# A change to a kernel

A Trainium2 kernel in raw Bass. Each change is traced through the code before it is run; then its result is given, and at the end why.

## The inputs

The reference program's inputs, by name, type and shape:

~~~text
x: float32 [4, 256, 256]
itok_BxS_13_99985: int32 [4, 256]
ctx_2048: float32 [4, 256, 256]
L0_ffn_Wg: float32 [8, 256]
L0_ffn_W1: float32 [8, 176, 256]
L0_ffn_W2: float32 [8, 176, 256]
L0_ffn_W3: float32 [8, 256, 176]
~~~

## The kernel

This version passes the check below.

~~~python
from contextlib import ExitStack
import concourse.bass as bass
from concourse import mybir
from concourse.alu_op_type import AluOpType as ALU
F32 = mybir.dt.float32
F32R = mybir.dt.float32r
I32 = mybir.dt.int32
U32 = mybir.dt.uint32
ACT = mybir.ActivationFunctionType
P = 128
TOKENS, D = 1024, 256
TILES = TOKENS // P
HALF_TILES = TILES // 2
HALF = HALF_TILES * P
KD = D // P
VOCAB, EXPERTS1, FF1 = 12500, 4, 256
EXPERTS2, FF2 = 8, 176
CHUNKS = (EXPERTS1 * FF1 // P, EXPERTS2 * FF2 // P)
ROWS = (P // EXPERTS1, P // EXPERTS2)
UP_COLS = (KD * P, 2 * KD * P)
PIECE = tuple(n + D for n in UP_COLS)
EPS = 1e-5
PER_EXPERT = VOCAB // EXPERTS1
LAG = 3
BUFFERS = 3
RING = 5
WARM = 12
STEPS = [(b, h, c) for b in range(2) for h in range(2) for c in range(CHUNKS[b])]
FIRST = {(b, h): STEPS.index((b, h, 0)) for b in range(2) for h in range(2)}
LAST = {(b, h): FIRST[b, h] + CHUNKS[b] - 1 for b in range(2) for h in range(2)}
NSTEPS = len(STEPS)
WAYS = ((0, 1), (1, 0), (1, 1))
WAY_START = {(0, 1): 0, (1, 0): LAST[0, 0] + 1, (1, 1): LAST[0, 1] + 1}
STAGES = {
    "sum": (None, 1, 2),
    "statistics": (None, 2, 3),
    "inverse_deviation": (1, 3, 5),
    "normalise": (None, 3, 4),
    "transpose_tokens": ((5, 0), (6, 0), (6, 1)),
    "tokens_hi": (5, 5, 6),
    "tokens_lo": (6, 5, 5),
    "scores": (None, (7, 0), (7, 0)),
    "score_rows": (None, 7, 7),
    "transpose_scores": (None, (7, 1), (7, 1)),
    "best_two": (None, 7, 8),
    "tanh": (None, 7, 8),
    "softmax": (None, 7, 8),
    "transpose_gates": ((3, 0), (8, 1), (10, 1)),
    "gates_out": (2, 7, 9),
}
FIRST_PIECES = 4
SPLIT_AT = {c - 3: (0, c) for c in range(FIRST_PIECES, CHUNKS[0])}
SPLIT_AT |= {(6, 8, 10, 14)[c]: (1, c) for c in range(4)}
SPLIT_AT |= {FIRST[1, 0] + c - 5: (1, c) for c in range(4, CHUNKS[1])}
VECTOR_LO = ((0, 0), (0, 5), (0, 6), (0, 7))
ROUTER_STEP = 6
def due(stage, q, slot=None):
    found = []
    for way, at in zip(WAYS, STAGES[stage]):
        if at is not None and at == ((q - WAY_START[way]) if slot is None else (q - WAY_START[way], slot)):
            found.append(way)
    return found
C_IDENT, C_IOTA = 0, P
CONSTS = P + EXPERTS2
def ffn_moe(nc, x, token_ids, weights1, weights2, router, consts, out):
    x_v = x.rearrange("(p t) d -> p t d", t=TILES)
    out_v = out.rearrange("(p t) d -> p t d", t=TILES)
    ctx = ExitStack()
    with ctx:
        def sb(name, shape, dt=F32):
            return ctx.enter_context(nc.sbuf_tensor(name, shape, dt))
        def sem(name):
            return ctx.enter_context(nc.semaphore(name))
        x_sb = sb("x_sb", [P, TILES, D])
        x2_sb = sb("x2_sb", [P, TILES, D])
        norm = sb("norm", [P, HALF_TILES, D])
        out_sb = x_sb
        ids_sb = sb("ids_sb", [P, TILES], I32)
        consts_sb = sb("consts_sb", [P, CONSTS])
        router_raw = sb("router_raw", [P, KD, EXPERTS2])
        router_hl = sb("router_hl", [P, KD, 2, EXPERTS2], F32R)
        raw = sb("raw", [P, RING, PIECE[1]])
        warm_sb = sb("warm_sb", [P, HALF], mybir.dt.bfloat16)
        w_hi = (sb("w_hi1", [P, CHUNKS[0], PIECE[0]], F32R), sb("w_hi2", [P, CHUNKS[1], PIECE[1]], F32R))
        w_lo = (sb("w_lo1", [P, CHUNKS[0], PIECE[0]], F32R), sb("w_lo2", [P, CHUNKS[1], PIECE[1]], F32R))
        hT_hi = sb("hT_hi", [P, 2, KD, HALF], F32R)
        hT_lo = sb("hT_lo", [P, 2, KD, HALF], F32R)
        gate = sb("gate", [P, 2, HALF])
        gate_rows = sb("gate_rows", [P, TILES, P])
        silu = sb("silu", [P, BUFFERS, HALF])
        gated = sb("gated", [P, BUFFERS, HALF])
        act = sb("act", [P, BUFFERS, HALF])
        act_hi = sb("act_hi", [P, BUFFERS, HALF], F32R)
        act_lo = sb("act_lo", [P, BUFFERS, HALF], F32R)
        reached = sb("reached", [P, EXPERTS1 + 1, TILES])
        one_hot = sb("one_hot", [P, EXPERTS1, TILES])
        stats = sb("stats", [P, TILES, 6])
        mv = sb("mv", [P, TILES, 2])
        var = sb("var", [P, TILES])
        rstd = sb("rstd", [P, TILES])
        minus_half = sb("minus_half", [P, TILES])
        score_part = sb("score_part", [P, HALF_TILES, EXPERTS2])
        score = sb("score", [P, HALF_TILES, EXPERTS2])
        top = sb("top", [P, HALF_TILES, 8])
        top_i = sb("top_i", [P, HALF_TILES, 8], U32)
        score_rows = sb("score_rows", [2 * EXPERTS2, HALF])
        gap = sb("gap", [P, HALF_TILES])
        th = sb("th", [P, HALF_TILES])
        prob = sb("prob", [P, 2, HALF_TILES])
        pick = sb("pick", [P, 2, HALF_TILES, EXPERTS2])
        w_tok = sb("w_tok", [P, HALF_TILES, EXPERTS2])
        z = [ctx.enter_context(nc.psum_tensor(f"z{i}", [P, HALF], F32)) for i in range(4)]
        y = [[ctx.enter_context(nc.psum_tensor(f"y{h}{i}", [P, 2 * D], F32)) for i in range(2)] for h in range(2)]
        x_in = [sem(f"x_in{i}") for i in range(TILES // 2)]
        ids_in, consts_in, router_in = sem("ids_in"), sem("consts_in"), sem("router_in")
        w_in = [[sem(f"w_in{b}_{c}") for c in range(CHUNKS[b])] for b in range(2)]
        w_hi_done, w_lo_pool, w_lo_vector = sem("w_hi_done"), sem("w_lo_pool"), sem("w_lo_vector")
        router_hi_done, router_lo_done = sem("router_hi_done"), sem("router_lo_done")
        reached_done, one_hot_done, gate_rows_done = sem("reached_done"), sem("one_hot_done"), sem("gate_rows_done")
        gate_T, gate_done = sem("gate_T"), sem("gate_done")
        var_done, rstd_done = sem("var_done"), sem("rstd_done")
        norm_done, norm_T = sem("norm_done"), sem("norm_T")
        hT_hi_done, hT_lo_done = sem("hT_hi_done"), sem("hT_lo_done")
        scored, score_rows_done, scores_T = sem("scored"), sem("score_rows_done"), sem("scores_T")
        gap_done, th_done = sem("gap_done"), sem("th_done")
        up_done, silu_done, gated_done, act_done = sem("up_done"), sem("silu_done"), sem("gated_done"), sem("act_done")
        act_hi_done, act_lo_done = sem("act_hi_done"), sem("act_lo_done")
        down_done, last_first_bank = sem("down_done"), sem("last_first_bank")
        warm_in, x2_done, out_ready, stored = sem("warm_in"), sem("x2_done"), sem("out_ready"), sem("stored")
        vector_chain = sem("vector_chain")
        block = ctx.enter_context(nc.Block())
        ident = consts_sb[:, C_IDENT:C_IDENT + P]
        iota = consts_sb[:, C_IOTA:C_IOTA + EXPERTS2]
        def piece_no(b, c):
            return b * CHUNKS[0] + c + 1
        def wait_lo(engine, b, c):
            vector = [p for p in VECTOR_LO if p <= (b, c)]
            if (b, c) in VECTOR_LO:
                engine.wait_ge(w_lo_vector, len(vector))
            else:
                engine.wait_ge(w_lo_pool, piece_no(b, c) - len(vector))
        def raw_piece(b, c):
            return raw[:, (piece_no(b, c) - 1) % RING, 0:PIECE[b]]
        def ln_no(b, h):
            return 2 * b + h
        LN_PARTS = ((0, range(0, 2)), (0, range(2, 4)), (1, range(4, 8)), (2, range(0, 4)), (3, range(4, 8)))
        def ln_part_no(n, t):
            return [i for i, (m, tiles) in enumerate(LN_PARTS) if m == n and t in tiles][0] + 1
        def gate_bank(b, h):
            return y[1][h] if b == 0 else y[h][0]
        def z_banks(q):
            return [z[q % 4]] if STEPS[q][0] == 0 else z[2 * (q % 2):2 * (q % 2) + 2]
        def tiles_of(h):
            return range(h * HALF_TILES, (h + 1) * HALF_TILES)
        @block.sync
        def _(sp):
            def load_piece(b, c):
                if piece_no(b, c) > RING:
                    n = piece_no(b, c) - RING - 1
                    wait_lo(sp, *((0, n) if n < CHUNKS[0] else (1, n - CHUNKS[0])))
                sp.dma_start(raw_piece(b, c), (weights1, weights2)[b][:, c, :]).then_inc(w_in[b][c], 16)
            def load_x(i):
                sp.dma_start(x_sb[:, 2 * i:2 * i + 2, :], x_v[:, 2 * i:2 * i + 2, :]).then_inc(x_in[i], 16)
            load_x(0)
            load_x(1)
            sp.dma_start(consts_sb[:], consts).then_inc(consts_in, 16)
            for c in range(3):
                load_piece(0, c)
            load_x(2)
            load_x(3)
            for c in range(3, CHUNKS[0]):
                load_piece(0, c)
            sp.dma_start(router_raw[:], router).then_inc(router_in, 16)
            for c in range(CHUNKS[1]):
                load_piece(1, c)
            for pair in range(TILES // 2):
                sp.wait_ge(out_ready, pair + 1)
                tiles = slice(2 * pair, 2 * pair + 2)
                sp.dma_start(out_v[:, tiles, :], out_sb[:, tiles, :]).then_inc(stored, 16)
            sp.wait_ge(stored, 16 * (TILES // 2))
        @block.gpsimd
        def _(pool):
            def weight_lo(b, c):
                pool.wait_ge(w_hi_done, piece_no(b, c))
                nc.gpsimd.tensor_tensor(w_lo[b][:, c, :], raw_piece(b, c), w_hi[b][:, c, :].bitcast(F32),
                                        ALU.subtract).then_inc(w_lo_pool, 1)
            def inverse_deviation(b, h):
                for part, (n, tiles) in enumerate(LN_PARTS):
                    if n == ln_no(b, h):
                        pool.wait_ge(var_done, part + 1)
                        cols = slice(tiles.start, tiles.stop)
                        nc.gpsimd.tensor_tensor(rstd[:, cols], var[:, cols], minus_half[:, cols], ALU.pow)\
                            .then_inc(rstd_done, 1)
            nc.gpsimd.memset(minus_half[:], -0.5).then_inc(reached_done, 1)
            nc.gpsimd.memset(reached[:, 0, :], 1.0).then_inc(reached_done, 1)
            nc.gpsimd.memset(reached[:, EXPERTS1, :], 0.0).then_inc(reached_done, 1)
            pool.wait_ge(ids_in, 16)
            for e in range(1, EXPERTS1):
                nc.gpsimd.tensor_scalar(reached[:, e, :], ids_sb[:], float(e * PER_EXPERT), None, ALU.is_ge)\
                    .then_inc(reached_done, 1)
            pool.wait_ge(reached_done, EXPERTS1 + 2)
            nc.gpsimd.tensor_tensor(one_hot[:], reached[:, 0:EXPERTS1, :], reached[:, 1:, :], ALU.subtract)\
                .then_inc(one_hot_done, 1)
            inverse_deviation(0, 0)
            for c in range(FIRST_PIECES):
                if (0, c) not in VECTOR_LO:
                    weight_lo(0, c)
            for q, (b, h, c) in enumerate(STEPS):
                if b == 0:
                    pool.wait_ge(silu_done, q + 1)
                    if q >= BUFFERS:
                        pool.wait_ge(act_done, q - BUFFERS + 1)
                    if c == 0:
                        pool.wait_ge(gate_done, ln_no(b, h) + 1)
                    nc.gpsimd.tensor_tensor(gated[:, q % BUFFERS, :], silu[:, q % BUFFERS, :], gate[:, h, :], ALU.mult)\
                        .then_inc(gated_done, 1)
                for way in due("inverse_deviation", q):
                    inverse_deviation(*way)
                if q in SPLIT_AT and SPLIT_AT[q] not in VECTOR_LO:
                    weight_lo(*SPLIT_AT[q])
        @block.scalar
        def _(act_e):
            def weight_hi(b, c):
                act_e.wait_ge(w_in[b][c], 16)
                nc.scalar.copy(w_hi[b][:, c, :], raw_piece(b, c)).then_inc(w_hi_done, 1)
            def tokens_hi(b, h):
                for k in range(KD):
                    act_e.wait_ge(norm_T, KD * ln_no(b, h) + k + 1)
                    if b == 1 and k == 0:
                        act_e.wait_ge(up_done, LAST[0, h] + 1)
                    nc.scalar.copy(hT_hi[:, h, k, :], y[h][k][:]).then_inc(hT_hi_done, 1)
            def gates_out(b, h):
                act_e.wait_ge(gate_T, ln_no(b, h) + 1)
                if b == 1:
                    act_e.wait_ge(gated_done, LAST[0, h] + 1)
                nc.scalar.copy(gate[:, h, :], gate_bank(b, h)[:]).then_inc(gate_done, 1)
            def round_act(q):
                act_e.wait_ge(act_done, q + 1)
                if q >= BUFFERS:
                    act_e.wait_ge(down_done, q - BUFFERS + 1)
                nc.scalar.copy(act_hi[:, q % BUFFERS, :], act[:, q % BUFFERS, :]).then_inc(act_hi_done, 1)
            def spread_gates(h):
                t0 = h * HALF_TILES
                rows = gate_rows[:, t0:t0 + HALF_TILES, :].rearrange("p t (e r) -> p t e r", r=ROWS[0])
                picks = one_hot[:, :, t0:t0 + HALF_TILES].rearrange("p e t -> p t e").unsqueeze(3)
                nc.scalar.copy(rows, picks.to_broadcast([P, HALF_TILES, EXPERTS1, ROWS[0]]))\
                    .then_inc(gate_rows_done, 1)
            act_e.dma_start(ids_sb[:], token_ids).then_inc(ids_in, 16)
            nc.scalar.preload_act_table(ACT.Silu)
            weight_hi(0, 0)
            act_e.wait_ge(one_hot_done, 1)
            spread_gates(0)
            weight_hi(0, 1)
            weight_hi(0, 2)
            tokens_hi(0, 0)
            weight_hi(0, 3)
            gates_out(0, 0)
            spread_gates(1)
            for q, (b, h, c) in enumerate(STEPS):
                act_e.wait_ge(up_done, q + 1)
                if q >= BUFFERS:
                    act_e.wait_ge(act_done, q - BUFFERS + 1)
                nc.scalar.activation(silu[:, q % BUFFERS, :], z_banks(q)[0][:], ACT.Silu).then_inc(silu_done, 1)
                if q >= 1:
                    round_act(q - 1)
                if q == ROUTER_STEP:
                    act_e.wait_ge(router_in, 16)
                    nc.scalar.copy(router_hl[:, :, 0, :], router_raw[:]).then_inc(router_hi_done, 1)
                for way in due("tokens_hi", q):
                    tokens_hi(*way)
                for _, hh in due("score_rows", q):
                    act_e.wait_ge(scored, hh + 1)
                    nc.scalar.copy(score_rows[:], y[hh][0][0:2 * EXPERTS2, :]).then_inc(score_rows_done, 1)
                for _, hh in due("tanh", q):
                    act_e.wait_ge(gap_done, hh + 1)
                    nc.scalar.activation(th[:], gap[:], ACT.Tanh, scale=0.5).then_inc(th_done, 1)
                for way in due("gates_out", q):
                    gates_out(*way)
                if q in SPLIT_AT:
                    weight_hi(*SPLIT_AT[q])
            round_act(NSTEPS - 1)
        @block.vector
        def _(dve):
            chain = [0]
            def link(ins):
                chain[0] += 1
                ins.then_inc(vector_chain, 1)
                dve.wait_ge(vector_chain, chain[0])
            def statistics(b, h, src):
                for n, tiles in LN_PARTS:
                    if n == ln_no(b, h):
                        for t in tiles:
                            if b == 0 and t % 2 == 0:
                                dve.wait_ge(x_in[t // 2], 16)
                            last = nc.vector.bn_stats(stats[:, t, :], src[:, t, :])
                        link(last)
                        for t in tiles:
                            last = nc.vector.bn_aggr(mv[:, t, :], stats[:, t, :])
                        link(last)
                        cols = slice(tiles.start, tiles.stop)
                        nc.vector.tensor_scalar(var[:, cols], mv[:, cols, 1], EPS, None, ALU.add).then_inc(var_done, 1)
            def normalise(b, h, src, parts=range(HALF_TILES)):
                if ln_no(b, h):
                    dve.wait_ge(norm_T, KD * ln_no(b, h))
                for i, t in [(i, h * HALF_TILES + i) for i in parts]:
                    dve.wait_ge(rstd_done, ln_part_no(ln_no(b, h), t))
                    nc.vector.tensor_scalar(norm[:, i, :], src[:, t, :], mv[:, t, 0:1], rstd[:, t:t + 1],
                                            ALU.subtract, ALU.mult).then_inc(norm_done, 1)
            def tokens_lo(b, h):
                for k in range(KD):
                    dve.wait_ge(hT_hi_done, KD * ln_no(b, h) + k + 1)
                    nc.vector.tensor_tensor(hT_lo[:, h, k, :], y[h][k][:], hT_hi[:, h, k, :].bitcast(F32),
                                            ALU.subtract).then_inc(hT_lo_done, 1)
            def add_bank(h, i, src, dst, done):
                t = h * HALF_TILES + 2 * i
                nc.vector.tensor_tensor(dst[:, t:t + 2, :].rearrange("p t d -> p (t d)"), y[h][i][:],
                                        src[:, t:t + 2, :].rearrange("p t d -> p (t d)"), ALU.add).then_inc(done, 1)
            def add_block(b, h, src, dst, done):
                dve.wait_ge(down_done, LAST[b, h] + 1)
                for i in range(2):
                    add_bank(h, i, src, dst, done)
            def best_two(h):
                dve.wait_ge(scores_T, h + 1)
                sc = y[h][1][:, 0:HALF_TILES * 2 * EXPERTS2].rearrange("p (t a e) -> p t a e", a=2, e=EXPERTS2)
                link(nc.vector.tensor_copy(score_part[:], sc[:, :, 1, :]))
                link(nc.vector.tensor_tensor(score[:], sc[:, :, 0, :], score_part[:], ALU.add))
                for i in range(HALF_TILES):
                    last = nc.vector.max(top[:, i, :], score[:, i, :])
                link(last)
                for i in range(HALF_TILES):
                    last = nc.vector.max_index(top_i[:, i, :], top[:, i, :], score[:, i, :])
                link(last)
                nc.vector.tensor_tensor(gap[:], top[:, :, 1], top[:, :, 0], ALU.subtract).then_inc(gap_done, 1)
                for j in range(2):
                    last = nc.vector.tensor_tensor(
                        pick[:, j, :, :], iota.unsqueeze(1).to_broadcast([P, HALF_TILES, EXPERTS2]),
                        top_i[:, :, j:j + 1].to_broadcast([P, HALF_TILES, EXPERTS2]), ALU.is_equal)
                link(last)
            def softmax_gates(h):
                dve.wait_ge(th_done, h + 1)
                for j, s in enumerate((-0.5, 0.5)):
                    last = nc.vector.tensor_scalar(prob[:, j, :], th[:], s, 0.5, ALU.mult, ALU.add)
                link(last)
                for j in range(2):
                    last = nc.vector.tensor_tensor(
                        pick[:, j, :, :], pick[:, j, :, :],
                        prob[:, j, :].unsqueeze(2).to_broadcast([P, HALF_TILES, EXPERTS2]), ALU.mult)
                link(last)
                link(nc.vector.tensor_tensor(w_tok[:], pick[:, 0, :, :], pick[:, 1, :, :], ALU.add))
                for i, t in enumerate(tiles_of(h)):
                    nc.vector.tensor_copy(gate_rows[:, t, :].rearrange("p (e r) -> p e r", r=ROWS[1]),
                                          w_tok[:, i, :].unsqueeze(2).to_broadcast([P, EXPERTS2, ROWS[1]]))\
                        .then_inc(gate_rows_done, 1)
            def act_low(q):
                dve.wait_ge(act_hi_done, q + 1)
                if q >= BUFFERS:
                    dve.wait_ge(down_done, q - BUFFERS + 1)
                i = q % BUFFERS
                nc.vector.tensor_tensor(act_lo[:, i, :], act[:, i, :], act_hi[:, i, :].bitcast(F32), ALU.subtract)\
                    .then_inc(act_lo_done, 1)
            def weight_lo(b, c):
                dve.wait_ge(w_hi_done, piece_no(b, c))
                nc.vector.tensor_tensor(w_lo[b][:, c, :], raw_piece(b, c), w_hi[b][:, c, :].bitcast(F32),
                                        ALU.subtract).then_inc(w_lo_vector, 1)
            nc.vector.memset(warm_sb[:], 0.0).then_inc(warm_in, 1)
            statistics(0, 0, x_sb)
            normalise(0, 0, x_sb)
            for c in range(FIRST_PIECES):
                if (0, c) in VECTOR_LO:
                    weight_lo(0, c)
            tokens_lo(0, 0)
            statistics(0, 1, x_sb)
            for q, (b, h, c) in enumerate(STEPS):
                i = q % BUFFERS
                if b == 1:
                    dve.wait_ge(up_done, q + 1)
                    if c == 0:
                        dve.wait_ge(gate_done, ln_no(b, h) + 1)
                    nc.vector.tensor_tensor(gated[:, i, :], gate[:, h, :], z_banks(q)[1][:], ALU.mult)\
                        .then_inc(gated_done, 1)
                if q >= 1:
                    act_low(q - 1)
                dve.wait_ge(gated_done, q + 1)
                if b == 1:
                    dve.wait_ge(silu_done, q + 1)
                factor = z_banks(q)[0][:] if b == 0 else silu[:, i, :]
                nc.vector.tensor_tensor(act[:, i, :], gated[:, i, :], factor, ALU.mult).then_inc(act_done, 1)
                if q in SPLIT_AT and SPLIT_AT[q] in VECTOR_LO:
                    weight_lo(*SPLIT_AT[q])
                if q == ROUTER_STEP:
                    dve.wait_ge(router_hi_done, 1)
                    nc.vector.tensor_tensor(router_hl[:, :, 1, :], router_raw[:], router_hl[:, :, 0, :].bitcast(F32),
                                            ALU.subtract).then_inc(router_lo_done, 1)
                for _, hh in due("sum", q):
                    add_block(0, hh, x_sb, x2_sb, x2_done)
                for _, hh in due("statistics", q):
                    dve.wait_ge(x2_done, 2 * hh + 2)
                    statistics(1, hh, x2_sb)
                for bb, hh in due("normalise", q):
                    normalise(bb, hh, x2_sb)
                if 1 <= q <= HALF_TILES:
                    normalise(0, 1, x_sb, (q - 1,))
                for way in due("tokens_lo", q):
                    tokens_lo(*way)
                for _, hh in due("best_two", q):
                    best_two(hh)
                for _, hh in due("softmax", q):
                    softmax_gates(hh)
                if q == LAST[1, 0] + LAG + 1:
                    add_block(1, 0, x2_sb, out_sb, out_ready)
            act_low(NSTEPS - 1)
            for i in range(2):
                if i == 0:
                    dve.wait_ge(last_first_bank, 1)
                else:
                    dve.wait_ge(down_done, NSTEPS)
                add_bank(1, i, x2_sb, out_sb, out_ready)
        @block.tensor
        def _(pe):
            def transpose_gates(b, h, bank):
                for i, t in enumerate(tiles_of(h)):
                    pe.wait_ge(gate_rows_done, h + 1 if b == 0 else 2 + t + 1)
                    last = nc.tensor.transpose(bank[:, i * P:(i + 1) * P], gate_rows[:, t, :], ident)
                last.then_inc(gate_T, 1)
            def transpose_tokens(b, h):
                for k in range(KD):
                    for i in range(HALF_TILES):
                        pe.wait_ge(norm_done, HALF_TILES * ln_no(b, h) + i + 1)
                        last = nc.tensor.transpose(y[h][k][:, i * P:(i + 1) * P], norm[:, i, k * P:(k + 1) * P], ident)
                    last.then_inc(norm_T, 1)
            def route_scores(h):
                pe.wait_ge(hT_lo_done, KD * ln_no(1, h) + KD)
                pe.wait_ge(router_lo_done, 1)
                for k in range(KD):
                    nc.tensor.matmul(y[h][0][0:2 * EXPERTS2, :], router_hl[:, k, :, :].rearrange("p a e -> p (a e)"),
                                     hT_hi[:, h, k, :], start=(k == 0), stop=False, skip_group_check=True)
                for k in range(KD):
                    last = nc.tensor.matmul(y[h][0][0:EXPERTS2, :], router_hl[:, k, 0, :], hT_lo[:, h, k, :],
                                            start=False, stop=(k == KD - 1), skip_group_check=True)
                last.then_inc(scored, 1)
            def transpose_scores(h):
                pe.wait_ge(score_rows_done, h + 1)
                for i in range(HALF_TILES):
                    last = nc.tensor.transpose(y[h][1][:, i * 2 * EXPERTS2:(i + 1) * 2 * EXPERTS2],
                                               score_rows[:, i * P:(i + 1) * P], ident[0:2 * EXPERTS2, 0:2 * EXPERTS2])
                last.then_inc(scores_T, 1)
            def up(q):
                b, h, c = STEPS[q]
                wait_lo(pe, b, c)
                if q >= len(z) and b == 0:
                    pe.wait_ge(act_done, q - len(z) + 1)
                elif b == 1 and q < FIRST[1, 0] + 2:
                    pe.wait_ge(act_done, 2 * q - FIRST[1, 0] - 2)
                elif b == 1:
                    pe.wait_ge(silu_done, q - 1)
                    pe.wait_ge(gated_done, q - 1)
                for m, bank in enumerate(z_banks(q)):
                    def product(w, tokens, k, **flags):
                        cols = slice((m * KD + k) * P, (m * KD + k + 1) * P)
                        return nc.tensor.matmul(bank[:], w[b][:, c, cols], tokens[:, h, k, :], **flags)
                    for k in range(KD):
                        if c == 0 and m == 0:
                            pe.wait_ge(hT_hi_done, KD * ln_no(b, h) + k + 1)
                        product(w_hi, hT_hi, k, start=(k == 0), stop=False)
                        product(w_lo, hT_hi, k, start=False, stop=False)
                    for k in range(KD):
                        if c == 0 and m == 0:
                            pe.wait_ge(hT_lo_done, KD * ln_no(b, h) + k + 1)
                        last = product(w_hi, hT_lo, k, start=False, stop=(k == KD - 1))
                last.then_inc(up_done, 1)
            def down(q):
                b, h, c = STEPS[q]
                pe.wait_ge(act_lo_done, q + 1)
                wd = slice(UP_COLS[b], PIECE[b])
                for i in range(HALF_TILES):
                    rows = slice(i * P, (i + 1) * P)
                    o = y[h][i // 2][:, (i % 2) * D:(i % 2 + 1) * D]
                    first = c == 0 and i % 2 == 0
                    for j, (a, w) in enumerate(((act_lo, w_hi), (act_hi, w_lo), (act_hi, w_hi))):
                        last = nc.tensor.matmul(o, a[:, q % BUFFERS, rows], w[b][:, c, wd], start=(first and j == 0),
                                                stop=(c == CHUNKS[b] - 1 and j == 2), skip_group_check=True)
                    if q == NSTEPS - 1 and i == 1:
                        last.then_inc(last_first_bank, 1)
                last.then_inc(down_done, 1)
            def warm():
                for _ in range(WARM):
                    nc.tensor.matmul(z[3][:], warm_sb[:, 0:P], warm_sb[:], start=True, stop=True)
            def stages(q, slot):
                for way in due("transpose_gates", q, slot):
                    transpose_gates(*way, gate_bank(*way))
                for bb, hh in due("transpose_tokens", q, slot):
                    if bb == 0:
                        pe.wait_ge(gate_done, 2)
                    else:
                        pe.wait_ge(x2_done, 2 * hh + 2)
                    transpose_tokens(bb, hh)
                for _, hh in due("scores", q, slot):
                    route_scores(hh)
                for _, hh in due("transpose_scores", q, slot):
                    transpose_scores(hh)
            pe.wait_ge(warm_in, 1)
            warm()
            pe.wait_ge(consts_in, 16)
            transpose_gates(0, 0, gate_bank(0, 0))
            transpose_tokens(0, 0)
            for q in range(NSTEPS + LAG):
                if q < NSTEPS:
                    up(q)
                stages(q, 0)
                if q >= LAG:
                    b, h, c = STEPS[q - LAG]
                    if c == 0:
                        if b == 0:
                            pe.wait_ge(hT_lo_done, KD * ln_no(0, h) + KD)
                        else:
                            pe.wait_ge(gate_done, ln_no(1, h) + 1)
                    down(q - LAG)
                stages(q, 1)
def kernel(x, itok_BxS_13_99985, ctx_2048, L0_ffn_Wg, L0_ffn_W1, L0_ffn_W2, L0_ffn_W3):
    import numpy as np
    import concourse.bacc as bacc
    from concourse.bass_utils import run_bass_kernel_spmd
    c1, c2 = CHUNKS
    ctx = np.asarray(ctx_2048)
    up1 = ctx.reshape(EXPERTS1, c1, ROWS[0], KD, P).transpose(4, 1, 3, 0, 2).reshape(P, c1, KD * P)
    down1 = ctx.reshape(EXPERTS1, D, c1, ROWS[0]).transpose(0, 3, 2, 1).reshape(P, c1, D)
    ups2 = [np.asarray(w).reshape(EXPERTS2, c2, ROWS[1], KD, P).transpose(4, 1, 3, 0, 2).reshape(P, c2, KD * P)
            for w in (L0_ffn_W1, L0_ffn_W2)]
    down2 = np.asarray(L0_ffn_W3).reshape(EXPERTS2, D, c2, ROWS[1]).transpose(0, 3, 2, 1).reshape(P, c2, D)
    consts = np.zeros((P, CONSTS), np.float32)
    consts[:, C_IDENT:C_IDENT + P] = np.eye(P)
    consts[:, C_IOTA:] = np.arange(EXPERTS2)
    arrays = {
        "x_dram": np.ascontiguousarray(np.asarray(x).reshape(TOKENS, D)),
        "token_ids_dram": np.ascontiguousarray(np.asarray(itok_BxS_13_99985).reshape(P, TILES)),
        "weights1_dram": np.ascontiguousarray(np.concatenate([up1, down1], axis=2)),
        "weights2_dram": np.ascontiguousarray(np.concatenate([*ups2, down2], axis=2)),
        "router_dram": np.ascontiguousarray(np.asarray(L0_ffn_Wg).reshape(EXPERTS2, KD, P).transpose(2, 1, 0)),
        "consts_dram": consts,
    }
    nc = bacc.Bacc("TRN2", target_bir_lowering=False, num_devices=1)
    ins = [nc.dram_tensor(n, a.shape, mybir.dt.from_np(a.dtype), kind="ExternalInput").ap() for n, a in arrays.items()]
    out = nc.dram_tensor("out_dram", (TOKENS, D), F32, kind="ExternalOutput").ap()
    ffn_moe(nc, *ins, out)
    r = run_bass_kernel_spmd(nc, [arrays], core_ids=[0])
    return r.results[0]["out_dram"].reshape(np.asarray(x).shape)
~~~

## The check

Each version is built for the chip and then run in the instruction-level simulator with its race detector on. The run must end, and the outputs must be finite and agree with the reference within bounds. A version can fail by a data race, a semaphore race, a deadlock, NaN or inf, wrong values, a read of memory that it has not written, or a refusal by the build. The simulator fills memory that was never written with NaN and refuses most reads of bytes that still belong to an earlier tile. The race detector takes semaphore waits and drains, with what follows from them, as order. Queue order serves between TensorE's matmuls and transposes, except in the row-tile case below; on another engine it does not order a compute instruction's write after an earlier compute instruction's read, whatever the distance. It also counts as data races, when nothing orders them, two engines on one PSUM bank and 32-partition quadrant, reads included; two matmuls from different row tiles of one tiling mode into one bank and quadrant; and two Pool instructions in which different Q7 cores both read or both write the same 16 partitions, the cores being counted from each operand's start partition. A wait on an engine's compute instruction covers its earlier compute instructions. Most reads of SBUF or PSUM bytes last written under another tensor's name are refused, padding included.

## Change 1, to the kernel above

~~~diff
--- before.py
+++ after.py
@@ -23,6 +23,7 @@
 PER_EXPERT = VOCAB // EXPERTS1
 LAG = 3
 BUFFERS = 3
+DVE_TILES = 2
 RING = 5
 WARM = 12
 STEPS = [(b, h, c) for b in range(2) for h in range(2) for c in range(CHUNKS[b])]
@@ -98,6 +99,8 @@
         mv = sb("mv", [P, TILES, 2])
         var = sb("var", [P, TILES])
         rstd = sb("rstd", [P, TILES])
+        shift = sb("shift", [P, TILES])
+        minus_mean = sb("minus_mean", [P, TILES])
         minus_half = sb("minus_half", [P, TILES])
         score_part = sb("score_part", [P, HALF_TILES, EXPERTS2])
         score = sb("score", [P, HALF_TILES, EXPERTS2])
@@ -120,6 +123,7 @@
         gate_T, gate_done = sem("gate_T"), sem("gate_done")
         var_done, rstd_done = sem("var_done"), sem("rstd_done")
         norm_done, norm_T = sem("norm_done"), sem("norm_T")
+        shift_done, norm_act = sem("shift_done"), sem("norm_act")
         hT_hi_done, hT_lo_done = sem("hT_hi_done"), sem("hT_lo_done")
         scored, score_rows_done, scores_T = sem("scored"), sem("score_rows_done"), sem("scores_T")
         gap_done, th_done = sem("gap_done"), sem("th_done")
@@ -191,6 +195,10 @@
                         cols = slice(tiles.start, tiles.stop)
                         nc.gpsimd.tensor_tensor(rstd[:, cols], var[:, cols], minus_half[:, cols], ALU.pow)\
                             .then_inc(rstd_done, 1)
+            def scaled_mean(h):
+                pool.wait_ge(rstd_done, ln_part_no(ln_no(1, h), h * HALF_TILES))
+                cols = slice(h * HALF_TILES + DVE_TILES, (h + 1) * HALF_TILES)
+                nc.gpsimd.tensor_tensor(shift[:, cols], minus_mean[:, cols], rstd[:, cols], ALU.mult).then_inc(shift_done, 1)
             nc.gpsimd.memset(minus_half[:], -0.5).then_inc(reached_done, 1)
             nc.gpsimd.memset(reached[:, 0, :], 1.0).then_inc(reached_done, 1)
             nc.gpsimd.memset(reached[:, EXPERTS1, :], 0.0).then_inc(reached_done, 1)
@@ -214,8 +222,10 @@
                         pool.wait_ge(gate_done, ln_no(b, h) + 1)
                     nc.gpsimd.tensor_tensor(gated[:, q % BUFFERS, :], silu[:, q % BUFFERS, :], gate[:, h, :], ALU.mult)\
                         .then_inc(gated_done, 1)
-                for way in due("inverse_deviation", q):
-                    inverse_deviation(*way)
+                for bb, hh in due("inverse_deviation", q):
+                    inverse_deviation(bb, hh)
+                    if bb == 1:
+                        scaled_mean(hh)
                 if q in SPLIT_AT and SPLIT_AT[q] not in VECTOR_LO:
                     weight_lo(*SPLIT_AT[q])
         @block.scalar
@@ -229,6 +239,14 @@
                     if b == 1 and k == 0:
                         act_e.wait_ge(up_done, LAST[0, h] + 1)
                     nc.scalar.copy(hT_hi[:, h, k, :], y[h][k][:]).then_inc(hT_hi_done, 1)
+            def normalise_rest(h):
+                act_e.wait_ge(shift_done, h + 1)
+                act_e.wait_ge(rstd_done, ln_part_no(ln_no(1, h), h * HALF_TILES))
+                act_e.wait_ge(norm_T, KD * ln_no(1, h))
+                for i in range(DVE_TILES, HALF_TILES):
+                    t = h * HALF_TILES + i
+                    nc.scalar.activation(norm[:, i, :], x2_sb[:, t, :], ACT.Identity, bias=shift[:, t:t + 1],
+                                         scale=rstd[:, t:t + 1]).then_inc(norm_act, 1)
             def gates_out(b, h):
                 act_e.wait_ge(gate_T, ln_no(b, h) + 1)
                 if b == 1:
@@ -266,6 +284,8 @@
                 if q == ROUTER_STEP:
                     act_e.wait_ge(router_in, 16)
                     nc.scalar.copy(router_hl[:, :, 0, :], router_raw[:]).then_inc(router_hi_done, 1)
+                for _, hh in due("normalise", q):
+                    normalise_rest(hh)
                 for way in due("tokens_hi", q):
                     tokens_hi(*way)
                 for _, hh in due("score_rows", q):
@@ -298,6 +318,8 @@
                             last = nc.vector.bn_aggr(mv[:, t, :], stats[:, t, :])
                         link(last)
                         cols = slice(tiles.start, tiles.stop)
+                        if b == 1:
+                            nc.vector.tensor_scalar(minus_mean[:, cols], mv[:, cols, 0], -1.0, None, ALU.mult)
                         nc.vector.tensor_scalar(var[:, cols], mv[:, cols, 1], EPS, None, ALU.add).then_inc(var_done, 1)
             def normalise(b, h, src, parts=range(HALF_TILES)):
                 if ln_no(b, h):
@@ -397,7 +419,7 @@
                     dve.wait_ge(x2_done, 2 * hh + 2)
                     statistics(1, hh, x2_sb)
                 for bb, hh in due("normalise", q):
-                    normalise(bb, hh, x2_sb)
+                    normalise(bb, hh, x2_sb, range(DVE_TILES))
                 if 1 <= q <= HALF_TILES:
                     normalise(0, 1, x_sb, (q - 1,))
                 for way in due("tokens_lo", q):
@@ -425,7 +447,12 @@
             def transpose_tokens(b, h):
                 for k in range(KD):
                     for i in range(HALF_TILES):
-                        pe.wait_ge(norm_done, HALF_TILES * ln_no(b, h) + i + 1)
+                        if b == 0:
+                            pe.wait_ge(norm_done, HALF_TILES * h + i + 1)
+                        elif i < DVE_TILES:
+                            pe.wait_ge(norm_done, 2 * HALF_TILES + DVE_TILES * h + i + 1)
+                        else:
+                            pe.wait_ge(norm_act, (HALF_TILES - DVE_TILES) * h + i - DVE_TILES + 1)
                         last = nc.tensor.transpose(y[h][k][:, i * P:(i + 1) * P], norm[:, i, k * P:(k + 1) * P], ident)
                     last.then_inc(norm_T, 1)
             def route_scores(h):
~~~

### Trace

1. Hunks in diff order.
- `DVE_TILES = 2`.
- SBUF `shift`, `minus_mean` [128, 8] fp32, 32 bytes a partition each.
- Semaphores `shift_done`, `norm_act`.
- Pool: `scaled_mean(h)` reads `minus_mean`, `rstd`, writes `shift`; called after `inverse_deviation` when `bb == 1`.
- ScalarE: `normalise_rest(h)` writes `norm[:, 2:4]` from `x2_sb`, `shift`, `rstd`; called for `due("normalise", q)` between the router copy and `tokens_hi`.
- VectorE: `statistics` writes `minus_mean` when `b == 1`; the late `normalise` covers `range(2)`.
- TensorE: new waits on `norm_done` and `norm_act` in `transpose_tokens`.

2. Constants. `CHUNKS` is (8, 11). Steps: (0,0) q 0-7, (0,1) q 8-15, (1,0) q 16-26, (1,1) q 27-37. `WAY_START` is 0, 8, 16. "statistics" falls at q=10 and 19. "inverse_deviation" (1, 3, 5) falls at q=1, 11, 21. "normalise" (None, 3, 4) falls at q=11 and 20. SBUF growth is 64 bytes, so no sum is needed.

3. `minus_mean`: is it written and visible before Pool reads it? The writer precedes `nc.vector.tensor_scalar(var...).then_inc(var_done, 1)` on VectorE, and its input `mv` was closed by `link(last)`. Pool executes `pool.wait_ge(var_done, part + 1)` inside `inverse_deviation` first: 4 for (1,0), 5 for (1,1). A wait on an engine's compute instruction covers its earlier compute instructions. Columns: h=0 writes 0-3 and reads 2-3; h=1 writes 4-7 and reads 6-7. Ordered and initialised.

4. `shift` on Pool: `rstd` was written by the Pool instruction just before. `ln_part_no(2, 0)` is 4 and `ln_part_no(3, 4)` is 5, so the added `rstd_done` wait is exactly for that producer. The Trainium skill's GPSIMD engine page asks for such a wait only when cores differ; it is here in any case. All operands start at partition 0 in SBUF, legal for Pool.

5. ScalarE operands: `bias=shift[:, t:t + 1]` and `scale=rstd[:, t:t + 1]` are per-partition fp32 pointers, and (x·rstd) + (−mean·rstd) is the same normalisation. The skill's ScalarE page lists such pointers as legal. `x2_sb` comes from VectorE; its adds precede `statistics`, which leads to `var_done`, Pool, `rstd_done`, so ScalarE's wait inherits the order.

6. `norm` slots 2-3: does ScalarE overwrite before the last transposes read them? `act_e.wait_ge(norm_T, KD * ln_no(1, h))` is 4 for h=0 and 6 for h=1: all transposes of the preceding way have finished. Earlier VectorE writes to those slots were read under `norm_done` by TensorE, so they are ordered too.

7. TensorE counts. Block 0 gives `norm_done` 8. For (1,0), i=0,1 wait 9, 10; for (1,1) they wait 11, 12. `norm_act`: h=0 waits 1, 2; h=1 waits 3, 4. Increments: two per half on each engine. The counts agree.

8. First late trip, q=11. ScalarE does silu(11), round_act(10), then waits `shift_done` ≥ 1. Pool must reach q=11: its q=10 `weight_lo(1, 2)` needs `w_hi_done` 11, which ScalarE supplied at q=10. Pool's q=11 product needs `silu_done` 12, already issued ahead of the wait on ScalarE, and `act_done` 9. Then `var_done` 4 comes from VectorE q=10, whose `add_block` at q=9 waits `down_done` 8, from TensorE iteration 10; that needs `act_lo_done` 8, long available. `weight_hi` has no entry at q=11. This trip completes.

9. Second late trip, q=20. ScalarE calls `normalise_rest(1)`, which begins `act_e.wait_ge(shift_done, h + 1)`, i.e. ≥ 2. The second increment comes from `scaled_mean(1)`, called only in Pool's iteration q=21. Can Pool get to q=21 while ScalarE sits in q=20?

10. `SPLIT_AT` for block 1: (6, 8, 10, 14) give c=0-3; then `FIRST[1, 0] + c - 5` = 11 + c for c=4..10, so q=15..21. Thus `SPLIT_AT[20] = (1, 9)` and `SPLIT_AT[21] = (1, 10)`. (1, 9) is not in `VECTOR_LO`, so Pool at q=20 runs `weight_lo(1, 9)`, which begins `pool.wait_ge(w_hi_done, piece_no(b, c))` with piece_no = 8 + 9 + 1 = 18.

11. Who raises `w_hi_done` to 18? Only ScalarE's `weight_hi`. Counts: 4 before the loop, 8 after q=4, 9 after q=6, 10 after q=8, 11 after q=10, 12 after q=14, then 13, 14, 15, 16, 17 at q=15, 16, 17, 18, 19. The eighteenth is `weight_hi(1, 9)` in ScalarE's q=20, at the very end: `if q in SPLIT_AT: weight_hi(*SPLIT_AT[q])`. `normalise_rest` stands ahead of it in the same iteration.

12. The cycle: ScalarE q=20 waits `shift_done` 2; Pool must first pass `weight_lo(1, 9)` at q=20; that waits `w_hi_done` 18; ScalarE raises it only after `normalise_rest(1)`. Each queue executes its waits in order, and no other engine increments either semaphore. Could Pool issue `scaled_mean(1)` earlier? `due("inverse_deviation", 20)` gives 20 − 16 = 4 against 5, so no.

13. Did the earlier placement have this edge? There VectorE waited `rstd_done` 5 at q=20, and ScalarE did not, so ScalarE reached `weight_hi(1, 9)` and released Pool. VectorE's q=20 product precedes its own wait. The new ScalarE wait is what closes the circle.

14. Does anything fail before q=20? The q=11 trip and its accesses closed in steps 3 to 8, and `tokens_hi(1, 0)` at q=13 receives `norm_T` from transposes whose waits are met. Everything downstream of q=20 stalls: `act_hi_done`, `down_done` and the stores never complete. The forecast is a certain hang on every schedule, from the wait for `shift_done` 2 against `w_hi_done` 18, with no race or wrong value met first.

Verdict before the run: it deadlocks (chance of passing: 2 in 100).

### Result

The version deadlocked.

~~~text
DeadlockException: Deadlock detected!
simulate(): machine quiescent with 28 timeline(s) still parked — deadlock:
  core 0 I-1568: parked on SemWait { wait: SyncWait { sync_type: semaphore, id: 138, ant_name: Some("norm_done"), wait_mode: sem_ge_imm, wait_value: Some(11), wait_reg: None }, receive_overhead_ns: 29 }
  core 0 I-195: parked on SemWait { wait: SyncWait { sync_type: semaphore, id: 126, ant_name: Some("w_hi_done"), wait_mode: sem_ge_imm, wait_value: Some(18), wait_reg: None }, receive_overhead_ns: 35 }
[cut]
~~~

## Trying a fix

Steps 9 to 12 found this fault. `w_hi_done` 18 is Pool's wait in `weight_lo(1, 9)`; `norm_done` 11 is TensorE's in `transpose_tokens(1, 1)`. The report is cut before any `shift_done` wait. Pool's `inverse_deviation(1, 1)` and `scaled_mean(1)` must precede that split, so slot 5 becomes 4.

~~~diff
--- before.py
+++ after.py
@@ -36,5 +36,5 @@
     "sum": (None, 1, 2),
     "statistics": (None, 2, 3),
-    "inverse_deviation": (1, 3, 5),
+    "inverse_deviation": (1, 3, 4),
     "normalise": (None, 3, 4),
     "transpose_tokens": ((5, 0), (6, 0), (6, 1)),
~~~

At q=20 Pool now waits for `var_done` 5, raised in VectorE's q=19 without needing the split of (1, 9), then raises `rstd_done` 5 and `shift_done` 2. ScalarE passes `normalise_rest(1)` and raises `w_hi_done` 18. The (1, 9) split comes later but is first needed by `up(25)`. Counts and space stay as they were. The remaining risks are the `ACT.Identity` path and rounding that flips a router choice; both look small. Chance of passing: 90 in 100.

The patched version passed the check.

The pass confirms that no cycle is left and nothing hidden behind it fails in the simulator; the patched version was not run on a chip. The patch cures the fault and keeps the whole change. It gives up one iteration of slack: Pool's (1, 9) split now stands behind `var_done` 5. "must precede that split" is too strong: by the code, `normalise_rest` placed below `weight_hi` would also do (not run).

## Why change 1 failed

The deciding rule comes from the code: a wait cannot be met by an increment that lies behind it, on its own engine or behind another engine's wait that depends on it. Before the change no wait ahead of `weight_hi(1, 9)` on ScalarE depended on Pool's `inverse_deviation(1, 1)`, so that copy ran and released Pool.

A chip would hang too, since the Trainium skill's PSUM page states that ScalarE and GpSimd queues are strict FIFO.

The trace in hindsight. The forecast of the trace was right, and steps 9 to 12 decided it. The recount agrees: four `weight_hi` before the loop, 8 after q=4, 12 after q=14, 17 after q=19, the eighteenth at q=20. TensorE's printed wait fits its having passed the first late normalisation, as step 8 held. The patched version leaves the accesses of steps 3 to 6 in place, and the simulator raised nothing against them. No step rested on left-out lines.

To carry over. When a stage is added to an engine inside a software-pipelined loop, find the iteration in which the producer's engine raises the awaited semaphore, and check every wait ahead of it against increments that the waiting engine issues after its own wait, in the same iteration or a later one, or that other engines issue only after those. Do it for each half, since here `STAGES` offsets of 3 and 3 were harmless while 5 and 4 closed a cycle.
